# A change to a kernel

A Trainium2 kernel in Tile for eight cores. Each change is traced through the code before it is run; then its result is given, and at the end why.

## The inputs

From the reference program:

~~~python
kernel_name = 'mk_flamingo_gated_d1_seqx_r8_37eb9a'
~~~

The reference program's inputs, by name, type and shape, before any split over the cores:

~~~text
x: bfloat16 [8, 100, 128]
ctx_512: bfloat16 [8, 1444, 64]
g_xattn: bfloat16 [1]
g_ffn: bfloat16 [1]
L0_xattn_Wq: bfloat16 [128, 1024]
L0_xattn_Wk: bfloat16 [64, 1024]
L0_xattn_Wv: bfloat16 [64, 1024]
L0_xattn_Wo: bfloat16 [1024, 128]
L0_xattn_bo: bfloat16 [128]
L0_ffn_w_gate: bfloat16 [352, 128]
L0_ffn_w_up: bfloat16 [352, 128]
L0_ffn_w_down: bfloat16 [128, 352]
~~~

## The kernel

This version passes the check below.

~~~python
import math
from concourse import bass, mybir
from concourse.masks import make_identity
F32 = mybir.dt.float32
BF16 = mybir.dt.bfloat16
F16 = mybir.dt.float16
I32 = mybir.dt.int32
ALU = mybir.AluOpType
ACT = mybir.ActivationFunctionType
AX = mybir.AxisListType
ET = mybir.EngineType
NB, N, D = 8, 100, 128
M, C = 1444, 64
MT, MR = 11, 36
IF = 352
IS = IF // 8
NG_W = 2 * IS + 32
KA = 128
KB = IF // 2 - KA
O_LO, O_G = D + 1, 2 * D + 2
O_A = O_G + 2 * IS
O_B = O_A + 32
PAY = O_B + 32
ALL = ("core_a", "core_b", "hbm")
def input_shard_spec():
    return {
        "x": (ALL, None, None),
        "ctx_512": (ALL, None, None),
        "L0_ffn_w_gate": (ALL, None),
        "L0_ffn_w_up": (ALL, None),
        "L0_ffn_w_down": (ALL, None),
        "L0_xattn_Wv": (None, ALL),
        "L0_xattn_Wo": (ALL, None),
    }
def b3(ap):
    return ap.rearrange("p (b k) -> p b k", k=16)
def kernel(tc, ins, outs):
    nc = tc.nc
    out = outs[0]
    x, ctx = ins["x"], ins["ctx_512"]
    V, S, G, T = nc.vector, nc.scalar, nc.gpsimd, nc.tensor
    with (
        tc.sbuf_pool(name="cst", bufs=1) as cp,
        tc.sbuf_pool(name="wrk", bufs=2) as wp,
        tc.psum_pool(name="ps", bufs=1) as pp,
        tc.manual_schedule(engines={ET.PE, ET.DVE, ET.Activation, ET.Pool, ET.SP}),
    ):
        def sb(shape, dt, name):
            return cp.tile(shape, dt, name=name)
        def ms(shape, dt, name):
            return pp.tile(shape, dt, name=name, tag="ms", bufs=2)
        x_sb = sb([N, D], BF16, "x_sb")
        ctx_c = sb([128, MT, C], BF16, "ctx_c")
        wq = sb([128, 1024], BF16, "wq")
        wk = sb([64, 1024], BF16, "wk")
        wv = sb([64, 128], BF16, "wv")
        wo = sb([128, D], BF16, "wo")
        tl = sb([128, C + 1], BF16, "tl")
        wgd = sb([NG_W, IF // 2], BF16, "wgd")
        gb = sb([128, 2], BF16, "gb")
        bo = sb([N, D], BF16, "bo")
        warm = sb([128, 512], BF16, "warm")
        wkTz = sb([128, 8, 2, 2, C], BF16, "wkTz")
        wv_bd = sb([128, 128], BF16, "wv_bd")
        ctxT = sb([128, 7, 128], BF16, "ctxT")
        ctxa = sb([128, MT, C + 1], BF16, "ctxa")
        NAT = 6
        ats = [sb([128, 832], BF16, f"at{k}") for k in range(NAT)]
        cst = sb([128, 3], F32, "cst")
        nc.sync.dma_start(out=x_sb[:], in_=x[0])
        S.dma_start(out=wq[:, 0:256], in_=ins["L0_xattn_Wq"][:, 0:256])
        S.preload_act_table_set("natural_log_exp_and_others")
        nc.sync.dma_start(out=wk[:, 0:256], in_=ins["L0_xattn_Wk"][:, 0:256])
        nc.sync.dma_start(out=ctx_c[:], in_=ctx[0, 0 : 128 * MT, :].rearrange("(p t) c -> p t c", t=MT))
        V.memset(warm[:], 0.0)
        V.memset(wkTz[:, 0:2], 0.0)
        V.memset(tl[:], 0.0)
        V.memset(wgd[:, D:], 0.0)
        V.memset(tl[0:MR, C : C + 1], 1.0)
        V.memset(tl[64 : 64 + MR, C : C + 1], 1.0)
        V.memset(cst[:, 0:1], 1e-5)
        V.memset(cst[:, 1:2], math.log(1e12))
        nc.sync.dma_start(out=tl[0:MR, 0:C], in_=ctx[0, 128 * MT : M, :])
        nc.sync.dma_start(out=tl[64 : 64 + MR, 0:C], in_=ctx[0, 128 * MT : M, :])
        nc.sync.dma_start(out=wk[:, 256:1024], in_=ins["L0_xattn_Wk"][:, 256:1024])
        nc.sync.dma_start(out=wq[:, 256:1024], in_=ins["L0_xattn_Wq"][:, 256:1024])
        ident = sb([128, 128], BF16, "ident")
        make_identity(nc, ident[:])
        ident16 = sb([128, 128], F16, "ident16")
        G.tensor_copy(out=ident16[:], in_=ident[:])
        V.memset(ctxT[64:128, 5:7, :], 0.0)
        V.memset(wkTz[:, 2:8], 0.0)
        G.memset(ctxa[:, :, C : C + 1], 1.0)
        for k in range(NAT):
            G.memset(ats[k][:, 600:832], 0.0)
        G.tensor_copy(out=ctxa[:, :, 0:C], in_=ctx_c[:])
        nc.sync.dma_start(out=wgd[0:IS, 0:D], in_=ins["L0_ffn_w_gate"][:, :])
        nc.sync.dma_start(out=wgd[IS : 2 * IS, 0:D], in_=ins["L0_ffn_w_up"][:, :])
        nc.sync.dma_start(out=wgd[2 * IS : NG_W, :], in_=ins["L0_ffn_w_down"].rearrange("r (t k) -> (r t) k", t=2))
        nc.sync.dma_start(out=wv[:], in_=ins["L0_xattn_Wv"][:, :])
        nc.sync.dma_start(out=wo[:], in_=ins["L0_xattn_Wo"][:, :])
        G.dma_start(out=gb[:, 0:1], in_=ins["g_xattn"][:].partition_broadcast(128))
        G.dma_start(out=gb[:, 1:2], in_=ins["g_ffn"][:].partition_broadcast(128))
        G.dma_start(out=bo[:], in_=ins["L0_xattn_bo"][:].partition_broadcast(N))
        G.memset(wv_bd[:], 0.0)
        wps = pp.tile([128, 512], F32, name="wps", tag="sc", bufs=2)
        for _ in range(6):
            T.matmul(wps[:], warm[:, 0:128], warm[:], start=True, stop=True)
        def ln_stats(srcs, name):
            k = len(srcs)
            sts = wp.tile([N, 6 * k], F32, name=name + "_st")
            for j, a in enumerate(srcs):
                V.bn_stats(out=sts[:, 6 * j : 6 * j + 6], in_=a)
            mv = wp.tile([N, 2], F32, name=name + "_mv")
            V.bn_aggr(out=mv[:], in_=sts[:])
            ln = wp.tile([N, 1], F32, name=name + "_ln")
            S.activation(out=ln[:], in_=mv[:, 1:2], func=ACT.Ln, bias=cst[0:N, 0:1])
            return mv, ln
        qt = sb([128, 4, 400], F16, "qt")
        xlT = sb([128, N], F16, "xlT")
        st = {}
        vcopy, scopy = V.tensor_copy, S.copy
        mv1, ln1 = ln_stats([x_sb[:]], "l1")
        rstd1 = wp.tile([N, 1], F32, name="rstd1")
        S.activation(out=rstd1[:], in_=ln1[:], func=ACT.Exp, scale=-0.5)
        def wk_tr(p0, p1):
            t = ms([128, 8, C], BF16, "wktp")
            for p in range(p0, p1):
                T.transpose(t[:, p - p0, :], wk[:, 128 * p : 128 * p + 128], ident[0:64, 0:64])
            st["wkt"] = t
        def wk_ev(p0, p1, r, cpy):
            n = p1 - p0
            sl = slice(64 * r, 64 * r + 64)
            cpy(out=wkTz[sl, p0:p1, r], in_=st["wkt"][sl, 0:n, :].unsqueeze(2).to_broadcast([64, n, 2, C]))
        wk_tr(0, 2)
        wk_ev(0, 2, 0, scopy)
        wk_ev(0, 2, 1, scopy)
        xl = sb([N, D], F16, "xl")
        V.tensor_scalar(out=xl[:], in0=x_sb[:], scalar1=mv1[:, 0:1], scalar2=rstd1[:], op0=ALU.subtract, op1=ALU.mult)
        def fill(n):
            for _ in range(n):
                T.matmul(wps[:, 0:128], warm[:, 0:128], warm[:, 0:128], start=True, stop=True)
        fill(2)
        cpp = pp.tile([128, 5, 128], BF16, name="cpp", tag="sc", bufs=2)
        def ctx_tr(g0, g1):
            for g in range(g0, g1):
                T.transpose(cpp[:, g, :], ctx_c[:, 2 * g : 2 * g + 2, :].rearrange("p t c -> p (t c)"), ident[:])
        xlT_p = pp.tile([128, N], F16, name="xlT_p", tag="pv1", bufs=1)
        T.transpose(xlT_p[:], xl[:], ident16[0:N, 0:N])
        vcopy(out=xlT[:], in_=xlT_p[:])
        ctx_tr(0, 1)
        fill(2)
        scopy(out=ctxT[:, 0:1, :], in_=cpp[:, 0:1, :])
        qT0 = sb([128, 2, N], F16, "qT0")
        q0p = [pp.tile([128, N], F32, name=f"q0p{j}", tag=f"pv{j}", bufs=1) for j in range(2)]
        for j in range(2):
            T.matmul(q0p[j][:], wq[:, 128 * j : 128 * j + 128], xlT[:], start=True, stop=True)
            (vcopy, scopy)[j](out=qT0[:, j], in_=q0p[j][:])
        ctx_tr(1, 4)
        qp0 = [ms([128, 2, N], F32, f"qp0{j}") for j in range(2)]
        for j in range(2):
            for r in range(2):
                T.matmul(
                    qp0[j][:, r, :], wkTz[:, j, r].rearrange("p two c -> p (two c)"), qT0[:, j], start=True, stop=True
                )
            (vcopy, scopy)[j](out=qt[:, 0, 200 * j : 200 * j + 200], in_=qp0[j][:].rearrange("p h n -> p (h n)"))
        def ctx_rest():
            ctx_tr(4, 5)
            c2 = pp.tile([128, 2, 128], BF16, name="c2", tag="pv0", bufs=1)
            T.transpose(c2[0:64, 0, :], ctx_c[:, 10, :], ident[:])
            T.transpose(c2[0:64, 1, 0:MR], tl[0:MR, 0:C], ident[0:MR, 0:MR])
            vcopy(out=ctxT[:, 1:5, :], in_=cpp[:, 1:5, :])
            vcopy(out=ctxT[0:64, 5, :], in_=c2[0:64, 0, :])
            vcopy(out=ctxT[64:128, 5, 0:MR], in_=c2[0:64, 1, 0:MR])
            vcopy(out=ctxT[64:128, 6, 64 : 64 + MR], in_=c2[0:64, 1, 0:MR])
        ctx_rest()
        fill(2)
        def q_mm(q):
            t = ms([128, 2, N], F32, "qmp")
            for j in range(2):
                T.matmul(t[:, j, :], wq[:, 256 * q + 128 * j : 256 * q + 128 * j + 128], xlT[:], start=True, stop=True)
            st["qmp"] = t
        def q_ev(q):
            qT = wp.tile([128, 2, N], F16, name="qT")
            vcopy(out=qT[:], in_=st["qmp"][:])
            st["qT"] = qT
        def qt_mm(q):
            t = ms([128, 4, N], F32, "qtp")
            for h in range(4):
                T.matmul(
                    t[:, h, :], wkTz[:, 2 * q + h // 2, h % 2].rearrange("p two c -> p (two c)"), st["qT"][:, h // 2, :],
                    start=True, stop=True,
                )
            st["qtp"] = t
        def qt_ev(q):
            vcopy(out=qt[:, q, :], in_=st["qtp"][:].rearrange("p h n -> p (h n)"))
        NG = 6
        def score(i):
            q, g = divmod(i, NG)
            sc = pp.tile([128, 1024], F32, name="sc", tag="sc", bufs=2)
            T.matmul(sc[:, 112:512], ctxT[0:64, g, :], qt[0:64, q, :], start=True, stop=True)
            if g < 5:
                w = 400
                T.matmul(sc[:, 512:912], ctxT[64:128, g, :], qt[64:128, q, :], start=True, stop=True)
            else:
                w = 200
                T.matmul(sc[:, 512:712], ctxT[64:128, 5, :], qt[64:128, q, 0:200], start=True, stop=False)
                T.matmul(sc[:, 512:712], ctxT[64:128, 6, :], qt[64:128, q, 200:400], start=False, stop=True)
            S.activation(out=ats[i % NAT][:, 0 : 400 + w], in_=sc[:, 112 : 512 + w], func=ACT.Exp, scale=0.125)
        pv = {}
        def pvmm(i):
            q, g = divmod(i, NG)
            at = ats[i % NAT]
            if g == 0:
                pv[q] = [pp.tile([128, 4, C + 1], F32, name=f"pv{r}", tag=f"pv{r}", bufs=1) for r in range(2)]
            for u in range(2):
                t = 2 * g + u
                for h in range(4):
                    for r in range(2):
                        sl = slice(64 * r, 64 * r + 64)
                        if t < MT:
                            o = u * 400 + h * N
                            rhs = ctxa[sl, t, :]
                        else:
                            if h // 2 != r:
                                continue
                            o = 400 + (h % 2) * N
                            rhs = tl[sl, :]
                        T.matmul(
                            pv[q][r][:, h, :], at[sl, o : o + 128], rhs, start=t == 0 and h == 0, stop=t >= MT - 1,
                            skip_group_check=True,
                        )
        xacc = [sb([N, D + 1], F32, f"xacc{k}") for k in range(2)]
        tg = sb([128, 2], F32, "tg")
        def fin_a(q, eng=None):
            sB = wp.tile([N, 4, C + 1], F32, name="sB")
            vcopy(out=sB[:], in_=pv[q][1][0:N])
            s = wp.tile([N, 4, C + 1], F32, name="s")
            V.tensor_tensor(out=s[:], in0=pv[q][0][0:N], in1=sB[:], op=ALU.add)
            rec = wp.tile([N, 4, 1], F32, name="rec")
            V.reciprocal(out=rec[:], in_=s[:, :, C : C + 1])
            on = wp.tile([N, 4, C], F16, name="on")
            (eng or G).tensor_tensor(out=on[:], in0=s[:, :, 0:C], in1=rec[:].to_broadcast([N, 4, C]), op=ALU.mult)
            st["on", q] = on
        def fin_b(q):
            otp = ms([128, 2, N], F16, "otp")
            for j in range(2):
                T.transpose(otp[:, j, :], st["on", q][:, 2 * j : 2 * j + 2].rearrange("p h c -> p (h c)"), ident16[0:N, 0:N])
            st["otp"] = otp
        def fin_be(q):
            ot = sb([128, 2, N], F16, f"ot{q}")
            vcopy(out=ot[:], in_=st["otp"][:])
            st["ot", q] = ot
        def acc_mm(p, ot):
            for k, o in enumerate((0, O_LO)):
                T.matmul(
                    st["acc"][:], ot, wall[:, p, o : o + D + 1], start=p == 0 and k == 0, stop=p == 7 and k == 1,
                    skip_group_check=True,
                )
        def fin_c(q):
            if q == 0:
                st["acc"] = ms([N, D + 1], F32, "acc")
            for j in range(2):
                acc_mm(2 * q + j, st["ot", q][:, j, :])
        def dummy(n):
            t = pp.tile([128, 512], F32, name="dum", tag="sc", bufs=2)
            for _ in range(n):
                T.matmul(t[:], warm[:, 0:128], warm[:], start=True, stop=True)
        def fin_last():
            p0, p1 = pv[3]
            sB, s_, rec, on, ot = [], [], [], [], []
            otp = [ms([128, N], F16, "otl"), pp.tile([128, N], F16, name="otl1", tag="sc", bufs=2)]
            acc = st["acc"]
            for j in range(2):
                hs = slice(2 * j, 2 * j + 2)
                sB.append(wp.tile([N, 2, C + 1], F32, name=f"lsB{j}"))
                scopy(out=sB[j][:], in_=p1[0:N, hs])
            for j in range(2):
                hs = slice(2 * j, 2 * j + 2)
                s_.append(wp.tile([N, 2, C + 1], F32, name=f"ls{j}"))
                V.tensor_tensor(out=s_[j][:], in0=p0[0:N, hs], in1=sB[j][:], op=ALU.add)
            for j in range(2):
                rec.append(wp.tile([N, 2, 1], F32, name=f"lrec{j}"))
                V.reciprocal(out=rec[j][:], in_=s_[j][:, :, C : C + 1])
            for j in range(2):
                on.append(wp.tile([N, 2, C], F16, name=f"lon{j}"))
                V.tensor_tensor(out=on[j][:], in0=s_[j][:, :, 0:C], in1=rec[j][:].to_broadcast([N, 2, C]), op=ALU.mult)
            dummy(4)
            for j in range(2):
                T.transpose(otp[j][:], on[j][:].rearrange("p h c -> p (h c)"), ident16[0:N, 0:N])
            for j in range(2):
                ot.append(wp.tile([128, N], F16, name=f"lot{j}"))
                (scopy, vcopy)[j](out=ot[j][:], in_=otp[j][:])
                acc_mm(6 + j, ot[j][:])
            for o in (slice(0, 64), slice(64, D + 1)):
                V.scalar_tensor_tensor(
                    out=xacc[1][:, o], in0=acc[:, o], scalar=tg[0:N, 0:1], in1=xacc[0][:, o], op0=ALU.mult, op1=ALU.add
                )
        pay = sb([128, PAY], F16, "pay")
        wall = sb([128, NB, PAY], F16, "wall")
        G.memset(pay[:, O_B:PAY], 0.0)
        def wv_tr():
            t = ms([128, C], BF16, "wvtp")
            T.transpose(t[:], wv[:], ident[0:64, 0:64])
            st["wvt"] = t
        def wv_ev():
            for r in range(2):
                sl = slice(64 * r, 64 * r + 64)
                vcopy(out=wv_bd[sl, C * r : C * r + C], in_=st["wvt"][sl])
        def wvo_mm():
            t = ms([128, D], F32, "wvp")
            T.matmul(t[:], wv_bd[:], wo[:], start=True, stop=True)
            st["wvp"] = t
        def wvo_ev():
            sm = sb([128, 1], F32, "sm")
            V.tensor_reduce(out=sm[:], in_=st["wvp"][:], axis=AX.X, op=ALU.add)
            wf = sb([128, D + 1], F32, "wf")
            V.tensor_scalar(out=wf[:, D : D + 1], in0=sm[:], scalar1=1.0 / D, scalar2=None, op0=ALU.mult)
            V.tensor_scalar(out=wf[:, 0:D], in0=st["wvp"][:], scalar1=wf[:, D : D + 1], scalar2=None, op0=ALU.subtract)
            G.tensor_copy(out=pay[:, 0 : D + 1], in_=wf[:])
            G.tensor_tensor(out=pay[:, O_LO : O_LO + D + 1], in0=wf[:], in1=pay[:, 0 : D + 1], op=ALU.subtract)
        def gates():
            e2, e3, e4 = (sb([128, 2], F32, f"e{k}") for k in (2, 3, 4))
            yield S.activation(out=e2[:], in_=gb[:], func=ACT.Exp, scale=2.0)
            yield V.tensor_scalar(out=e3[:], in0=e2[:], scalar1=1.0, scalar2=None, op0=ALU.add)
            yield V.reciprocal(out=e4[:], in_=e3[:])
            yield V.tensor_scalar(out=tg[:], in0=e4[:], scalar1=-2.0, scalar2=1.0, op0=ALU.mult, op1=ALU.add)
            xb = sb([N, D], F32, "xb")
            yield V.scalar_tensor_tensor(out=xb[:], in0=bo[:], scalar=tg[0:N, 0:1], in1=x_sb[:], op0=ALU.mult, op1=ALU.add)
            sx = sb([N, 6], F32, "sx")
            yield V.bn_stats(out=sx[:], in_=xb[:])
            mx = sb([N, 2], F32, "mx")
            yield V.bn_aggr(out=mx[:], in_=sx[:])
            G.tensor_copy(out=xacc[0][:, D : D + 1], in_=mx[:, 0:1])
            yield G.tensor_scalar(out=xacc[0][:, 0:D], in0=xb[:], scalar1=mx[:, 0:1], scalar2=None, op0=ALU.subtract)
        def e2m1(ex, v):
            return V.tensor_scalar(out=ex, in0=v.bitcast(I32), scalar1=0x7F800000, scalar2=None, op0=ALU.bitwise_and)
        def magic(mg, ex):
            return V.tensor_scalar(out=mg, in0=ex.bitcast(F32), scalar1=96.0, scalar2=96.0, op0=ALU.mult, op1=ALU.max)
        def wquant(src, rows, nblk, dst, nm):
            w = nblk * 16
            am, sc, rs, rt = (sb([128, nblk], F32, nm + k) for k in ("am", "sc", "rs", "rt"))
            xn = sb([128, w], F32, nm + "xn")
            ex = sb([128, w], I32, nm + "ex")
            mg, t, qq = (sb([128, w], BF16, nm + k) for k in ("_mg", "_t", "_qq"))
            R = slice(0, rows)
            yield V.tensor_reduce(out=am[R], in_=b3(src), axis=AX.X, op=ALU.max, apply_absolute_value=True)
            yield V.tensor_scalar(out=sc[R], in0=am[R], scalar1=1.0 / 6.0, scalar2=1e-12, op0=ALU.mult, op1=ALU.max)
            yield V.reciprocal(out=rs[R], in_=sc[R])
            yield V.tensor_scalar(out=rt[R], in0=rs[R], scalar1=1.0 - 2.0**-15, scalar2=None, op0=ALU.mult)
            yield G.tensor_tensor(out=b3(xn[R]), in0=b3(src), in1=rt[R].unsqueeze(2).to_broadcast([rows, nblk, 16]), op=ALU.mult)
            yield e2m1(ex[R], xn[R])
            yield magic(mg[R], ex[R])
            yield V.tensor_tensor(out=t[R], in0=xn[R], in1=mg[R], op=ALU.add)
            yield V.tensor_tensor(out=qq[R], in0=t[R], in1=mg[R], op=ALU.subtract)
            yield G.tensor_tensor(out=b3(dst), in0=b3(qq[R]), in1=sc[R].unsqueeze(2).to_broadcast([rows, nblk, 16]), op=ALU.mult)
        wq4 = sb([128, IF // 2], F16, "wq4")
        qg = wquant(wgd[:], NG_W, 11, wq4[0:NG_W], "wg")
        CH = [(0, KA), (KA, KB), (KA + KB, KA), (2 * KA + KB, KB)]
        def wgd_tr():
            t = ms([128, NG_W], F16, "wgta")
            T.transpose(t[:], wq4[0:NG_W, 0:KA], ident16[0:NG_W, 0:NG_W])
            t2 = ms([KB, NG_W], F16, "wgtb")
            T.transpose(t2[:], wq4[0:NG_W, KA : KA + KB], ident16[0:NG_W, 0:NG_W])
            st["wgt"] = t, t2
        def wgd_ev():
            vcopy(out=pay[:, O_G : O_G + NG_W], in_=st["wgt"][0][:])
            vcopy(out=pay[0:KB, O_B : O_B + 32], in_=st["wgt"][1][:, 2 * IS : NG_W])
        mine = sb([N, D], BF16, "mine")
        every = sb([N // 2, NB, 2, D], BF16, "every")
        with tc.collective(replica_groups=[list(range(8))], shared_outs=[wall[:], every[:]], sems=2) as cc:
            s_w, s_o = cc.sems
            inc = {}
            def wsend():
                inc["w"] = cc.remote_dma_broadcast_einops(wall[:], pay[:], remote_sem=s_w, repeat="R p f -> S p R f")
                cc.wait_inc(s_w, inc["w"], acquire=[wall[:]])
            pre, post = {}, {}
            gt = gates()
            nx = lambda *gs: [lambda g=g: next(g) for g in gs]
            def at_pre(i, *fs):
                pre.setdefault(i, []).extend(fs)
            def at_post(i, *fs):
                post.setdefault(i, []).extend(fs)
            at_post(0, lambda: wk_tr(2, 8))
            at_pre(1, lambda: wk_ev(2, 8, 0, vcopy))
            at_post(1, lambda: q_mm(1))
            at_pre(2, lambda: q_ev(1), lambda: wk_ev(2, 8, 1, vcopy))
            at_pre(3, *nx(qg, gt))
            at_post(3, lambda: qt_mm(1), lambda: q_mm(2))
            at_pre(4, lambda: qt_ev(1), lambda: q_ev(2), *nx(qg, gt))
            at_pre(5, *nx(qg, gt))
            at_post(5, wv_tr)
            at_pre(6, wv_ev, *nx(qg, qg, gt))
            at_post(6, lambda: qt_mm(2), lambda: q_mm(3))
            at_pre(7, lambda: qt_ev(2), lambda: q_ev(3), *nx(gt))
            at_pre(8, lambda: fin_a(0), *nx(qg, gt))
            at_pre(9, *nx(qg, gt, qg))
            at_post(9, lambda: qt_mm(3), wvo_mm)
            at_pre(10, lambda: qt_ev(3), *nx(qg, gt, qg))
            at_pre(11, wvo_ev)
            at_post(11, lambda: fin_b(0))
            at_pre(12, lambda: fin_be(0))
            at_post(13, wgd_tr)
            at_pre(14, wgd_ev, wsend, lambda: fin_a(1))
            at_post(17, lambda: fin_b(1))
            at_pre(18, lambda: fin_be(1))
            at_post(19, lambda: fin_c(0))
            at_pre(20, lambda: fin_a(2, V))
            at_post(20, lambda: fin_c(1))
            at_post(21, lambda: fin_b(2))
            at_pre(22, lambda: fin_be(2))
            at_post(22, lambda: fin_c(2))
            pend = []
            NI = 4 * NG
            for i in range(NI):
                score(i)
                pend.append(i)
                for f in pre.get(i, []):
                    f()
                n = 0
                while pend and n < 2:
                    lag = 4 if pend[0] % NG == 0 and pend[0] else 2
                    if i < pend[0] + lag:
                        break
                    pvmm(pend.pop(0))
                    n += 1
                for f in post.get(i, []):
                    f()
            for k in pend:
                pvmm(k)
            fin_last()
            xc = xacc[1]
            H2 = [slice(0, 64), slice(64, 128)]
            sq = sb([N, D], F32, "sq")
            ss = sb([N, 1], F32, "ss")
            S.activation(out=sq[:], in_=xc[:, 0:D], func=ACT.Square, accum_out=ss[:])
            ln2, r12, rstd2 = (sb([N, 1], F32, k) for k in ("ln2", "r12", "rstd2"))
            S.activation(out=ln2[:], in_=ss[:], func=ACT.Ln, scale=1.0 / D, bias=cst[0:N, 0:1])
            S.activation(out=r12[:], in_=ln2[:], func=ACT.Exp, scale=-0.5, bias=cst[0:N, 1:2])
            S.activation(out=rstd2[:], in_=ln2[:], func=ACT.Exp, scale=-0.5)
            S.preload_act_table_set("silu_and_others")
            x1 = sb([N, D], F32, "x1")
            G.tensor_scalar(out=x1[:], in0=xc[:, 0:D], scalar1=xc[:, D : D + 1], scalar2=None, op0=ALU.add)
            class Q:
                def __init__(z, src, dst, nblk, nm):
                    w = nblk * 16
                    z.src, z.dst = src, dst
                    z.am, z.sc, z.rs, z.s2 = (sb([N, nblk], F32, nm + k) for k in ("am", "sc", "rs", "s2"))
                    z.xn = sb([N, w], F32, nm + "xn")
                    z.ex = sb([N, w], I32, nm + "ex")
                    z.mg, z.t, z.q = (sb([N, w], BF16, nm + k) for k in ("_mg", "_t", "_qq"))
                    z.bc = lambda a: a.unsqueeze(2).to_broadcast([N, nblk, 16])
                    z.dsc = z.sc
                def red(z):
                    V.tensor_reduce(out=z.am[:], in_=b3(z.src), axis=AX.X, op=ALU.max, apply_absolute_value=True)
                def scl(z, clamp):
                    V.tensor_scalar(out=z.sc[:], in0=z.am[:], scalar1=1.0 / 6.0, scalar2=clamp, op0=ALU.mult, op1=ALU.max)
                def rcp(z):
                    V.reciprocal(out=z.rs[:], in_=z.sc[:])
                def rsc(z, r):
                    V.tensor_scalar(out=z.s2[:], in0=z.sc[:], scalar1=r, scalar2=None, op0=ALU.mult)
                    z.dsc = z.s2
                def nrm(z, e=V):
                    e.tensor_tensor(out=b3(z.xn[:]), in0=b3(z.src), in1=z.bc(z.rs[:]), op=ALU.mult)
                def exp2(z):
                    e2m1(z.ex[:], z.xn[:])
                def mag(z):
                    magic(z.mg[:], z.ex[:])
                def r1(z):
                    V.tensor_tensor(out=z.t[:], in0=z.xn[:], in1=z.mg[:], op=ALU.add)
                def r2(z):
                    V.tensor_tensor(out=z.q[:], in0=z.t[:], in1=z.mg[:], op=ALU.subtract)
                def out(z):
                    V.tensor_tensor(out=b3(z.dst), in0=b3(z.q[:]), in1=z.bc(z.dsc[:]), op=ALU.mult)
            xq = sb([N, D], F16, "xq")
            xam, x6, xrs, xs2 = (sb([N, 8], F32, f"x{k}") for k in ("am", "six", "rs", "s2"))
            qs = [Q(xc[:, o], xq[:, o], 4, f"xq{k}") for k, o in enumerate(H2)]
            for k, z in enumerate(qs):
                b = slice(4 * k, 4 * k + 4)
                z.am, z.rs, z.dsc = xam[:, b], xrs[:, b], xs2[:, b]
                z.red()
            V.tensor_scalar(out=x6[:], in0=xam[:], scalar1=1.0 / 6.0, scalar2=1e-30, op0=ALU.mult, op1=ALU.max)
            V.reciprocal(out=xrs[:], in_=x6[:])
            for z in qs:
                V.scalar_tensor_tensor(
                    out=b3(z.xn[:]), in0=z.bc(z.rs[:]), scalar=r12[:], in1=b3(z.src), op0=ALU.min, op1=ALU.mult
                )
            for z in qs:
                z.exp2()
            V.tensor_scalar(out=xs2[:], in0=x6[:], scalar1=rstd2[:], scalar2=1e-12, op0=ALU.mult, op1=ALU.max)
            for step in (Q.mag, Q.r1, Q.r2, Q.out):
                for z in qs:
                    step(z)
            dummy(9)
            xqp = ms([128, N], F16, "xqp")
            T.transpose(xqp[:], xq[:], ident16[0:N, 0:N])
            xqT = sb([128, N], F16, "xqT")
            vcopy(out=xqT[:], in_=xqp[:])
            hq = sb([N, IF], BF16, "hq")
            hT = sb([128, 4, N], BF16, "hT")
            hh = sb([N, IF], F32, "hh")
            sg = sb([N, IF], F32, "sg")
            wgv = wall[:, :, O_G : O_G + IS]
            wuv = wall[:, :, O_G + IS : O_A]
            def rcols(v, k):
                return v[:, 4 * k : 4 * k + 4, :]
            gpa = [pp.tile([N, 4, IS], F32, name=f"gp{k}", tag=f"pv{k}", bufs=1) for k in range(2)]
            upa = [ms([N, 4, IS], F32, f"up{k}") for k in range(2)]
            fl = lambda a: a[:].rearrange("p r j -> p (r j)")
            for k in range(2):
                T.matmul(gpa[k][:], xqT[:], rcols(wgv, k), start=True, stop=True)
            for k in range(2):
                T.matmul(upa[k][:], xqT[:], rcols(wuv, k), start=True, stop=True)
            HV = [slice(0, 176), slice(176, 352)]
            for k, o in enumerate(HV):
                S.activation(out=sg[:, o], in_=fl(gpa[k]), func=ACT.Silu)
            for k, o in enumerate(HV):
                V.tensor_tensor(out=hh[:, o], in0=sg[:, o], in1=fl(upa[k]), op=ALU.mult)
            ham, h6, hrs = (sb([N, 22], F32, f"h{k}") for k in ("am", "six", "rs"))
            qs = [Q(hh[:, o], hq[:, o], 11, f"h{k}") for k, o in enumerate(HV)]
            for k, z in enumerate(qs):
                b = slice(11 * k, 11 * k + 11)
                z.am, z.rs, z.dsc = ham[:, b], hrs[:, b], h6[:, b]
                z.red()
            V.tensor_scalar(out=h6[:], in0=ham[:], scalar1=1.0 / 6.0, scalar2=1e-12, op0=ALU.mult, op1=ALU.max)
            V.reciprocal(out=hrs[:], in_=h6[:])
            qs[0].nrm()
            qs[1].nrm(G)
            for step in (Q.exp2, Q.mag, Q.r1, Q.r2, Q.out):
                for z in qs:
                    step(z)
            dummy(10)
            for k, (o, w) in enumerate(CH):
                hp = pp.tile([128, N], BF16, name=f"hp{k}", tag=("pv0", "pv1", "sc", "sc")[k], bufs=(1, 1, 2, 2)[k])
                T.transpose(hp[0:w, :], hq[:, o : o + w], ident[0:N, 0:N])
                (scopy, scopy, vcopy, scopy)[k](out=hT[0:w, k], in_=hp[0:w, :])
            dp = ms([N, NB, 16], F32, "dp")
            for k, (o, w) in enumerate(CH):
                ob = (O_A, O_B)[k % 2]
                wdv = wall[0:w, :, ob : ob + 32].rearrange("p r (d t) -> p r d t", t=2)[:, :, :, k // 2]
                T.matmul(dp[:], hT[0:w, k, :], wdv, start=k == 0, stop=k == 3)
            V.scalar_tensor_tensor(out=mine[:], in0=dp[:].rearrange("p r d -> p (r d)"), scalar=tg[0:N, 1:2], in1=x1[:], op0=ALU.mult, op1=ALU.add)
            inc["o"] = cc.remote_dma_broadcast_einops(every[:], mine[:], remote_sem=s_o, repeat="R (p t) f -> S p R t f", sizes={"t": 2})
            cc.wait_inc(s_o, inc["o"], acquire=[every[:]])
        nc.sync.dma_start(out=out.rearrange("r (p t) f -> p r (t f)", t=2), in_=every[:].rearrange("p r t f -> p r (t f)"))
~~~

## The check

Each version is built for the chip and then run in the instruction-level simulator with its race detector on. The run must end, and the outputs must be finite and agree with the reference within bounds. A version can fail by a data race, a semaphore race, a deadlock, NaN or inf, wrong values, a read of memory that it has not written, or a refusal by the build. The simulator fills memory that was never written with NaN and refuses most reads of bytes that still belong to an earlier tile. Tile gives a tile its slot at its first write; tiles of one tag take their slots in the order in which the code first writes them, while other ready work may be reordered; a deadlock over slots is found when the kernel is built.

## Change 1, to the kernel above

~~~diff
--- before.py
+++ after.py
@@ -45,8 +45,11 @@
         tc.psum_pool(name="ps", bufs=1) as pp,
         tc.manual_schedule(engines={ET.PE, ET.DVE, ET.Activation, ET.Pool, ET.SP}),
     ):
+        tiles = {}
         def sb(shape, dt, name):
-            return cp.tile(shape, dt, name=name)
+            if name not in tiles:
+                tiles[name] = cp.tile(shape, dt, name=name)
+            return tiles[name]
         def ms(shape, dt, name):
             return pp.tile(shape, dt, name=name, tag="ms", bufs=2)
         x_sb = sb([N, D], BF16, "x_sb")
@@ -232,11 +235,15 @@
                         )
         xacc = [sb([N, D + 1], F32, f"xacc{k}") for k in range(2)]
         tg = sb([128, 2], F32, "tg")
+        rsum = sb([N, 16], F32, "rsum")
+        ones = sb([N, 1], BF16, "ones")
+        G.memset(ones[:], 1.0)
         def fin_a(q, eng=None):
             sB = wp.tile([N, 4, C + 1], F32, name="sB")
             vcopy(out=sB[:], in_=pv[q][1][0:N])
             s = wp.tile([N, 4, C + 1], F32, name="s")
             V.tensor_tensor(out=s[:], in0=pv[q][0][0:N], in1=sB[:], op=ALU.add)
+            G.tensor_copy(out=rsum[:, 4 * q : 4 * q + 4], in_=s[:, :, C])
             rec = wp.tile([N, 4, 1], F32, name="rec")
             V.reciprocal(out=rec[:], in_=s[:, :, C : C + 1])
             on = wp.tile([N, 4, C], F16, name="on")
@@ -279,6 +286,7 @@
                 hs = slice(2 * j, 2 * j + 2)
                 s_.append(wp.tile([N, 2, C + 1], F32, name=f"ls{j}"))
                 V.tensor_tensor(out=s_[j][:], in0=p0[0:N, hs], in1=sB[j][:], op=ALU.add)
+                G.tensor_copy(out=rsum[:, 12 + 2 * j : 14 + 2 * j], in_=s_[j][:, :, C])
             for j in range(2):
                 rec.append(wp.tile([N, 2, 1], F32, name=f"lrec{j}"))
                 V.reciprocal(out=rec[j][:], in_=s_[j][:, :, C : C + 1])
@@ -292,6 +300,7 @@
                 ot.append(wp.tile([128, N], F16, name=f"lot{j}"))
                 (scopy, vcopy)[j](out=ot[j][:], in_=otp[j][:])
                 acc_mm(6 + j, ot[j][:])
+        def x1_ev(acc):
             for o in (slice(0, 64), slice(64, D + 1)):
                 V.scalar_tensor_tensor(
                     out=xacc[1][:, o], in0=acc[:, o], scalar=tg[0:N, 0:1], in1=xacc[0][:, o], op0=ALU.mult, op1=ALU.add
@@ -429,18 +438,6 @@
             for k in pend:
                 pvmm(k)
             fin_last()
-            xc = xacc[1]
-            H2 = [slice(0, 64), slice(64, 128)]
-            sq = sb([N, D], F32, "sq")
-            ss = sb([N, 1], F32, "ss")
-            S.activation(out=sq[:], in_=xc[:, 0:D], func=ACT.Square, accum_out=ss[:])
-            ln2, r12, rstd2 = (sb([N, 1], F32, k) for k in ("ln2", "r12", "rstd2"))
-            S.activation(out=ln2[:], in_=ss[:], func=ACT.Ln, scale=1.0 / D, bias=cst[0:N, 0:1])
-            S.activation(out=r12[:], in_=ln2[:], func=ACT.Exp, scale=-0.5, bias=cst[0:N, 1:2])
-            S.activation(out=rstd2[:], in_=ln2[:], func=ACT.Exp, scale=-0.5)
-            S.preload_act_table_set("silu_and_others")
-            x1 = sb([N, D], F32, "x1")
-            G.tensor_scalar(out=x1[:], in0=xc[:, 0:D], scalar1=xc[:, D : D + 1], scalar2=None, op0=ALU.add)
             class Q:
                 def __init__(z, src, dst, nblk, nm):
                     w = nblk * 16
@@ -472,74 +469,158 @@
                     V.tensor_tensor(out=z.q[:], in0=z.t[:], in1=z.mg[:], op=ALU.subtract)
                 def out(z):
                     V.tensor_tensor(out=b3(z.dst), in0=b3(z.q[:]), in1=z.bc(z.dsc[:]), op=ALU.mult)
-            xq = sb([N, D], F16, "xq")
-            xam, x6, xrs, xs2 = (sb([N, 8], F32, f"x{k}") for k in ("am", "six", "rs", "s2"))
-            qs = [Q(xc[:, o], xq[:, o], 4, f"xq{k}") for k, o in enumerate(H2)]
-            for k, z in enumerate(qs):
-                b = slice(4 * k, 4 * k + 4)
-                z.am, z.rs, z.dsc = xam[:, b], xrs[:, b], xs2[:, b]
-                z.red()
-            V.tensor_scalar(out=x6[:], in0=xam[:], scalar1=1.0 / 6.0, scalar2=1e-30, op0=ALU.mult, op1=ALU.max)
-            V.reciprocal(out=xrs[:], in_=x6[:])
-            for z in qs:
-                V.scalar_tensor_tensor(
-                    out=b3(z.xn[:]), in0=z.bc(z.rs[:]), scalar=r12[:], in1=b3(z.src), op0=ALU.min, op1=ALU.mult
-                )
-            for z in qs:
-                z.exp2()
-            V.tensor_scalar(out=xs2[:], in0=x6[:], scalar1=rstd2[:], scalar2=1e-12, op0=ALU.mult, op1=ALU.max)
-            for step in (Q.mag, Q.r1, Q.r2, Q.out):
+            def ffn(acc, mid, load, late):
+                x1_ev(acc)
+                xc = xacc[1]
+                H2 = [slice(0, 64), slice(64, 128)]
+                sq = sb([N, D], F32, "sq")
+                ss = sb([N, 1], F32, "ss")
+                S.activation(out=sq[:], in_=xc[:, 0:D], func=ACT.Square, accum_out=ss[:])
+                ln2, r12, rstd2 = (sb([N, 1], F32, k) for k in ("ln2", "r12", "rstd2"))
+                S.activation(out=ln2[:], in_=ss[:], func=ACT.Ln, scale=1.0 / D, bias=cst[0:N, 0:1])
+                S.activation(out=r12[:], in_=ln2[:], func=ACT.Exp, scale=-0.5, bias=cst[0:N, 1:2])
+                S.activation(out=rstd2[:], in_=ln2[:], func=ACT.Exp, scale=-0.5)
+                S.preload_act_table_set("silu_and_others")
+                x1 = sb([N, D], F32, "x1")
+                G.tensor_scalar(out=x1[:], in0=xc[:, 0:D], scalar1=xc[:, D : D + 1], scalar2=None, op0=ALU.add)
+                xq = sb([N, D], F16, "xq")
+                xam, x6, xrs, xs2 = (sb([N, 8], F32, f"x{k}") for k in ("am", "six", "rs", "s2"))
+                qs = [Q(xc[:, o], xq[:, o], 4, f"xq{k}") for k, o in enumerate(H2)]
+                for k, z in enumerate(qs):
+                    b = slice(4 * k, 4 * k + 4)
+                    z.am, z.rs, z.dsc = xam[:, b], xrs[:, b], xs2[:, b]
+                    z.red()
+                V.tensor_scalar(out=x6[:], in0=xam[:], scalar1=1.0 / 6.0, scalar2=1e-30, op0=ALU.mult, op1=ALU.max)
+                V.reciprocal(out=xrs[:], in_=x6[:])
                 for z in qs:
-                    step(z)
-            dummy(9)
-            xqp = ms([128, N], F16, "xqp")
-            T.transpose(xqp[:], xq[:], ident16[0:N, 0:N])
-            xqT = sb([128, N], F16, "xqT")
-            vcopy(out=xqT[:], in_=xqp[:])
-            hq = sb([N, IF], BF16, "hq")
-            hT = sb([128, 4, N], BF16, "hT")
-            hh = sb([N, IF], F32, "hh")
-            sg = sb([N, IF], F32, "sg")
-            wgv = wall[:, :, O_G : O_G + IS]
-            wuv = wall[:, :, O_G + IS : O_A]
-            def rcols(v, k):
-                return v[:, 4 * k : 4 * k + 4, :]
-            gpa = [pp.tile([N, 4, IS], F32, name=f"gp{k}", tag=f"pv{k}", bufs=1) for k in range(2)]
-            upa = [ms([N, 4, IS], F32, f"up{k}") for k in range(2)]
-            fl = lambda a: a[:].rearrange("p r j -> p (r j)")
-            for k in range(2):
-                T.matmul(gpa[k][:], xqT[:], rcols(wgv, k), start=True, stop=True)
-            for k in range(2):
-                T.matmul(upa[k][:], xqT[:], rcols(wuv, k), start=True, stop=True)
-            HV = [slice(0, 176), slice(176, 352)]
-            for k, o in enumerate(HV):
-                S.activation(out=sg[:, o], in_=fl(gpa[k]), func=ACT.Silu)
-            for k, o in enumerate(HV):
-                V.tensor_tensor(out=hh[:, o], in0=sg[:, o], in1=fl(upa[k]), op=ALU.mult)
-            ham, h6, hrs = (sb([N, 22], F32, f"h{k}") for k in ("am", "six", "rs"))
-            qs = [Q(hh[:, o], hq[:, o], 11, f"h{k}") for k, o in enumerate(HV)]
-            for k, z in enumerate(qs):
-                b = slice(11 * k, 11 * k + 11)
-                z.am, z.rs, z.dsc = ham[:, b], hrs[:, b], h6[:, b]
-                z.red()
-            V.tensor_scalar(out=h6[:], in0=ham[:], scalar1=1.0 / 6.0, scalar2=1e-12, op0=ALU.mult, op1=ALU.max)
-            V.reciprocal(out=hrs[:], in_=h6[:])
-            qs[0].nrm()
-            qs[1].nrm(G)
-            for step in (Q.exp2, Q.mag, Q.r1, Q.r2, Q.out):
+                    V.scalar_tensor_tensor(
+                        out=b3(z.xn[:]), in0=z.bc(z.rs[:]), scalar=r12[:], in1=b3(z.src), op0=ALU.min, op1=ALU.mult
+                    )
                 for z in qs:
-                    step(z)
-            dummy(10)
-            for k, (o, w) in enumerate(CH):
-                hp = pp.tile([128, N], BF16, name=f"hp{k}", tag=("pv0", "pv1", "sc", "sc")[k], bufs=(1, 1, 2, 2)[k])
-                T.transpose(hp[0:w, :], hq[:, o : o + w], ident[0:N, 0:N])
-                (scopy, scopy, vcopy, scopy)[k](out=hT[0:w, k], in_=hp[0:w, :])
-            dp = ms([N, NB, 16], F32, "dp")
-            for k, (o, w) in enumerate(CH):
-                ob = (O_A, O_B)[k % 2]
-                wdv = wall[0:w, :, ob : ob + 32].rearrange("p r (d t) -> p r d t", t=2)[:, :, :, k // 2]
-                T.matmul(dp[:], hT[0:w, k, :], wdv, start=k == 0, stop=k == 3)
-            V.scalar_tensor_tensor(out=mine[:], in0=dp[:].rearrange("p r d -> p (r d)"), scalar=tg[0:N, 1:2], in1=x1[:], op0=ALU.mult, op1=ALU.add)
+                    z.exp2()
+                V.tensor_scalar(out=xs2[:], in0=x6[:], scalar1=rstd2[:], scalar2=1e-12, op0=ALU.mult, op1=ALU.max)
+                for step in (Q.mag, Q.r1, Q.r2, Q.out):
+                    for z in qs:
+                        step(z)
+                mid()
+                xqp = ms([128, N], F16, "xqp")
+                T.transpose(xqp[:], xq[:], ident16[0:N, 0:N])
+                xqT = sb([128, N], F16, "xqT")
+                vcopy(out=xqT[:], in_=xqp[:])
+                hq = sb([N, IF], BF16, "hq")
+                hT = sb([128, 4, N], BF16, "hT")
+                hh = sb([N, IF], F32, "hh")
+                sg = sb([N, IF], F32, "sg")
+                wgv = wall[:, :, O_G : O_G + IS]
+                wuv = wall[:, :, O_G + IS : O_A]
+                def rcols(v, k):
+                    return v[:, 4 * k : 4 * k + 4, :]
+                gpa = [pp.tile([N, 4, IS], F32, name=f"gp{k}", tag=f"pv{k}", bufs=1) for k in range(2)]
+                upa = [ms([N, 4, IS], F32, f"up{k}") for k in range(2)]
+                fl = lambda a: a[:].rearrange("p r j -> p (r j)")
+                for k in range(2):
+                    T.matmul(gpa[k][:], xqT[:], rcols(wgv, k), start=True, stop=True)
+                for k in range(2):
+                    T.matmul(upa[k][:], xqT[:], rcols(wuv, k), start=True, stop=True)
+                HV = [slice(0, 176), slice(176, 352)]
+                for k, o in enumerate(HV):
+                    S.activation(out=sg[:, o], in_=fl(gpa[k]), func=ACT.Silu)
+                load()
+                for k, o in enumerate(HV):
+                    V.tensor_tensor(out=hh[:, o], in0=sg[:, o], in1=fl(upa[k]), op=ALU.mult)
+                ham, h6, hrs = (sb([N, 22], F32, f"h{k}") for k in ("am", "six", "rs"))
+                qs = [Q(hh[:, o], hq[:, o], 11, f"h{k}") for k, o in enumerate(HV)]
+                for k, z in enumerate(qs):
+                    b = slice(11 * k, 11 * k + 11)
+                    z.am, z.rs, z.dsc = ham[:, b], hrs[:, b], h6[:, b]
+                    z.red()
+                V.tensor_scalar(out=h6[:], in0=ham[:], scalar1=1.0 / 6.0, scalar2=1e-12, op0=ALU.mult, op1=ALU.max)
+                V.reciprocal(out=hrs[:], in_=h6[:])
+                qs[0].nrm()
+                qs[1].nrm(G)
+                for step in (Q.exp2, Q.mag, Q.r1, Q.r2, Q.out):
+                    for z in qs:
+                        step(z)
+                late()
+                for k, (o, w) in enumerate(CH):
+                    hp = pp.tile([128, N], BF16, name=f"hp{k}", tag=("pv0", "pv1", "sc", "sc")[k], bufs=(1, 1, 2, 2)[k])
+                    T.transpose(hp[0:w, :], hq[:, o : o + w], ident[0:N, 0:N])
+                    (scopy, scopy, vcopy, scopy)[k](out=hT[0:w, k], in_=hp[0:w, :])
+                dp = ms([N, NB, 16], F32, "dp")
+                for k, (o, w) in enumerate(CH):
+                    ob = (O_A, O_B)[k % 2]
+                    wdv = wall[0:w, :, ob : ob + 32].rearrange("p r (d t) -> p r d t", t=2)[:, :, :, k // 2]
+                    T.matmul(dp[:], hT[0:w, k, :], wdv, start=k == 0, stop=k == 3)
+                V.scalar_tensor_tensor(out=mine[:], in0=dp[:].rearrange("p r d -> p (r d)"), scalar=tg[0:N, 1:2], in1=x1[:], op0=ALU.mult, op1=ALU.add)
+            flag = {}
+            def mid():
+                cl = sb([N, 16], F32, "cl")
+                bad = sb([N, 16], BF16, "bad")
+                G.tensor_scalar(out=cl[:], in0=rsum[:], scalar1=1e-20, scalar2=1e20, op0=ALU.max, op1=ALU.min)
+                V.tensor_tensor(out=bad[:], in0=cl[:], in1=rsum[:], op=ALU.not_equal)
+                dummy(9)
+                fp = pp.tile([1, 16], F32, name="fp", tag="sc", bufs=2)
+                T.matmul(fp[:], ones[:], bad[:], start=True, stop=True)
+                flag["p"] = fp
+            def load():
+                fi = sb([1, 1], I32, "fi")
+                with nc.allow_low_precision("count of at most 1600"):
+                    V.tensor_reduce(out=fi[:], in_=flag["p"][:], axis=AX.X, op=ALU.add)
+                flag["v"] = nc.values_load(fi[0:1, 0:1], min_val=0, max_val=1600)
+            none = lambda: None
+            ffn(st["acc"], mid, load, lambda: dummy(10))
+            with tc.If(flag["v"] != 0, preferred_fallthrough_block=False):
+                onf = sb([N, 16 * C], F16, "onf")
+                p_a = sb([N, 768], BF16, "p_a")
+                p_b = sb([N, 676], BF16, "p_b")
+                pT = sb([128, 12, N], BF16, "pT")
+                qf = qt[:].rearrange("p q n -> p (q n)")
+                fo = ctxT[:].rearrange("p g m -> p (g m)")
+                with tc.For_i(0, 16, 1) as h:
+                    sa = pp.tile([N, 1024], F32, name="sa", tag="sc", bufs=2)
+                    sbb = pp.tile([N, 1024], F32, name="sbb", tag="sc", bufs=2)
+                    qh = sb([128, N], F16, "fqh")
+                    vcopy(out=qh[:], in_=qf[:, bass.ds(h * N, N)])
+                    for dst, rows, w in ((sa, slice(0, 64), 768), (sbb, slice(64, 128), 676)):
+                        for o in (0, 512):
+                            e = min(o + 512, w)
+                            T.matmul(dst[:, o:e], qh[rows, :], fo[rows, o:e], start=True, stop=True)
+                    mx = sb([N, 3], F32, "fmx")
+                    V.tensor_reduce(out=mx[:, 0:1], in_=sa[:, 0:768], axis=AX.X, op=ALU.max)
+                    V.tensor_reduce(out=mx[:, 1:2], in_=sbb[:, 0:676], axis=AX.X, op=ALU.max)
+                    V.tensor_reduce(out=mx[:, 2:3], in_=mx[:, 0:2], axis=AX.X, op=ALU.max)
+                    nb = sb([N, 1], F32, "fnb")
+                    V.tensor_scalar(out=nb[:], in0=mx[:, 2:3], scalar1=-0.125, scalar2=None, op0=ALU.mult)
+                    S.activation(out=p_a[:], in_=sa[:, 0:768], func=ACT.Exp, scale=0.125, bias=nb[:])
+                    S.activation(out=p_b[:], in_=sbb[:, 0:676], func=ACT.Exp, scale=0.125, bias=nb[:])
+                    ch = [(p_a, 128 * g, 128, ctxa[:, 2 * g, :]) for g in range(6)]
+                    ch += [(p_b, 128 * g, 128, ctxa[:, 2 * g + 1, :]) for g in range(5)]
+                    ch += [(p_b, 640, MR, tl[0:MR, :])]
+                    for hf in range(2):
+                        t = ms([128, 6, N], BF16, "ftp")
+                        for k in range(6):
+                            src, o, w, _ = ch[6 * hf + k]
+                            T.transpose(t[0:w, k, :], src[:, o : o + w], ident[0:N, 0:N])
+                        if hf:
+                            vcopy(out=pT[:, 6:11, :], in_=t[:, 0:5, :])
+                            vcopy(out=pT[0:MR, 11, :], in_=t[0:MR, 5, :])
+                        else:
+                            vcopy(out=pT[:, 0:6, :], in_=t[:])
+                    po = pp.tile([N, C + 1], F32, name="po", tag="pv0", bufs=1)
+                    for k, (_, _, w, rhs) in enumerate(ch):
+                        T.matmul(po[:], pT[0:w, k, :], rhs, start=k == 0, stop=k == 11)
+                    fr = sb([N, 1], F32, "ffr")
+                    V.reciprocal(out=fr[:], in_=po[:, C : C + 1])
+                    V.tensor_scalar(out=onf[:, bass.ds(h * C, C)], in0=po[:, 0:C], scalar1=fr[:], scalar2=None, op0=ALU.mult)
+                st["acc"] = pp.tile([N, D + 1], F32, name="facc", tag="pv1", bufs=1)
+                S.preload_act_table_set("natural_log_exp_and_others")
+                for p in range(8):
+                    t = ms([128, N], F16, "fot")
+                    T.transpose(t[:], onf[:, 128 * p : 128 * p + 128], ident16[0:N, 0:N])
+                    fot = sb([128, N], F16, f"fot{p % 2}")
+                    vcopy(out=fot[:], in_=t[:])
+                    acc_mm(p, fot[:])
+                ffn(st["acc"], none, none, none)
             inc["o"] = cc.remote_dma_broadcast_einops(every[:], mine[:], remote_sem=s_o, repeat="R (p t) f -> S p R t f", sizes={"t": 2})
             cc.wait_inc(s_o, inc["o"], acquire=[every[:]])
         nc.sync.dma_start(out=out.rearrange("r (p t) f -> p r (t f)", t=2), in_=every[:].rearrange("p r t f -> p r (t f)"))
~~~

### Trace

1. Hunks in order.
   - `sb` becomes memoised by name, so every `sb` tile in pool `cst` is touched.
   - New SBUF tiles are `rsum` [100,16] F32 and `ones` [100,1] BF16. `fin_a` and `fin_last` gain a Pool copy of column `C` of `s` into `rsum`.
   - The tail of `fin_last` becomes `x1_ev(acc)`.
   - The FFN becomes `ffn(acc, mid, load, late)`. `mid` computes `cl`, `bad` and PSUM tile `fp` (tag `sc`). `load` reduces `fp` to `fi` and loads a register.
   - A new `tc.If` holds a 16-trip `tc.For_i` (tags `sc`, `ms`, `pv0`), a projection (tag `pv1`, `ms`) and a second `ffn`. The broadcast of `mine` stays after it.

2. Does memoising merge two tiles that used to be separate?
   - The generated names are `wgam`, `wgsc`, `wgrs`, `wgrt` and the rest of that set, then `xq0am`, `xq1xn`, `h0am`, `h1_qq`.
   - The shared statistics are `xam`, `xsix`, `xrs`, `xs2`, `ham`, `hsix`, `hrs`. The gates use `e2`, `e3`, `e4`, `mx`, `sx`, `xb`.
   - The loop uses `fmx`, `fnb`, `ffr`, `fqh`, which differ from `mx`. `ot{q}` and `fot{p % 2}` differ as well.
   - No name is used twice with different shapes on the first pass. Only the second `ffn` reuses names, each with the same shape and dtype.
   - Without the memo, the second pass would make second tiles under one-buffer tags. With it, the second pass is an ordinary rewrite, ordered by Tile's access history.

3. Is every column of `rsum` written before `mid` reads it? `fin_a(q)` writes `4*q : 4*q+4`, which is 0:4, 4:8 and 8:12 for q = 0, 1, 2, called at 8, 14 and 20. `fin_last` writes `12+2*j : 14+2*j`, which is 12:14 and 14:16. All 16 columns on 100 partitions are covered. The source is `s` or `s_[j]` in SBUF, so Pool may read it; the Trainium skill's PSUM page bars Pool only from PSUM. `s[:, :, C]` is [100,4] and `s_[j][:, :, C]` is [100,2], matching the outputs. `wp` has two buffers, and the Pool read becomes one more accessor before `s` is released.

4. Removed lines: `x1_ev` was the tail of `fin_last` and is now the first call in `ffn`. The value passed is `st["acc"]`, set by `fin_c(0)`. The `acc = st["acc"]` left in `fin_last` is unused. The statistics, `x1` and the quantiser all follow `x1_ev`, so the `xacc[1]` order is unchanged.

5. `mid` operands.
   - `cl` is max 1e-20 then min 1e20 of `rsum`, on Pool, SBUF to SBUF. `bad` is a comparison of two FP32 tiles that both start at partition 0, so the cross-quadrant Vector hang does not apply.
   - The matmul has `ones` [100,1] stationary and `bad` [100,16] moving, both BF16, giving `fp` [1,16] F32 in one bank with start and stop. `ones` gets `G.memset(ones[:], 1.0)` long before.
   - Clamping returns the same FP32 bits for any in-range sum, so `bad` is 0 for ordinary sums. The largest count is 16 × 100 = 1600, the stated `max_val`.
   - The I32 reduction output is wrapped in `allow_low_precision`, and counts up to 1600 are exact in FP32.

6. Could `fp` jam the two `sc` slots? The order of first writes is: `dum` of `fin_last`, `otl1`, `dum` of `mid`, `fp`, `dum` of `late`, `hp2`, `hp3`. `otl1` is released by the `vcopy` into `ot[1]`, before `x1_ev`, so `fp` can take that slot. The `late` dummy takes the slot of the finished `mid` dummy. `hp2` needs `fp` released, which is the `tensor_reduce` in `load`, earlier on Vector than anything waiting on `hp2`. `hp3` needs the `late` dummy, which no one reads. No cycle forms.

7. Does `values_load` create a cycle?
   - Each engine that loads waits for `fi`. `fi` needs Vector's reduce, which needs `fp`, which needs PE after `bad`, which needs Pool's `cl`.
   - PE issues `fp` before `xqp`, `gpa` and `upa`, hence before its load. Pool issues `x1` and `cl` before its load. ACT has its two Silu operations before the load and nothing in the chain needs ACT after it. Vector's reduce precedes its own load.
   - The chain runs only backwards in program order, so it ends.

8. `ms` slots: `acc` holds one until `x1_ev`; `xqp` may then use either slot. `up0` and `up1` take both after `vcopy(out=xqT...)` frees `xqp`, and `dp` waits for the two `hh` products. That closes without a loop.

9. The `If` body must build even when skipped. Loop PSUM tiles:
   - `sa` and `sbb` are 4 KiB each, two banks apiece in the two `sc` slots. Matmul pieces are 0:512 and 512:768 or 512:676, each inside one bank.
   - `ftp` is 6 × 100 × 2 = 1200 B, `po` 260 B, `facc` 516 B, each within a bank.
   - `hp0` and `hp1` are read by `scopy` before the branch, so `pv0` and `pv1` are free on entry. `gp0` and `gp1` in the second `ffn` follow the last reads of `po` and `facc`.

10. Loop indices and contents.
   - `qf` has 1600 columns; h = 0 reads 0:100, h = 7 reads 700:800, h = 15 reads 1500:1600. `onf` has 1024 columns; the last trip writes 960:1024.
   - `fo` has 896 columns; rows 0:64 read 0:768, groups 0 to 5, all written. Rows 64:128 read 0:676, that is groups 0 to 4 and the first 36 of group 5, written by `ctxT[64:128, 5, 0:MR]`.
   - Chunk g of `p_a` pairs with `ctxa[:, 2g, :]`, t = 10 at g = 5. `p_b` pairs with t = 2g+1 up to 9, then 640:676 with `tl[0:MR, :]`. That is 704 + 704 + 36 = 1444 keys.
   - `pT` row 11 is written and read on 36 partitions only.

11. Dtypes: `ftp` is BF16 from BF16 with `ident`; `fot` is F16 from F16 with `ident16`; `acc_mm` multiplies F16 by F16 `wall`. Stationary rows 0:64 and 64:128 match the moving rows, and the two halves write different banks, so no row-tile collision arises. Heads 2p and 2p+1 sit in columns 128p, matching `acc_mm(2 * q + j, ...)`.

12. Does Exp in the loop run under the Silu table, since `natural_log_exp_and_others` is preloaded only after the loop? The Trainium skill's page on activation tables says a back-end pass puts a load before every activation that needs one. The preload is then a matter of timing. The question matters only when the branch is taken.

13. Collective: the branch contains no remote send, so cores may differ in taking it. `wall` was acquired by `wait_inc(s_w, ...)` at step 14 of the main loop, before the branch reads it. `mine` is written before the branch and perhaps again inside; the broadcast follows both. A peer's early write into `every` meets no local access before `wait_inc(s_o, ...)`.

14. Space: the branch adds 2048 + 1536 + 1352 + 2400 B and small tiles, against a kernel whose largest tiles are a few KiB. No SBUF limit is near.

15. Weighing. The ordinary path adds only a check on sums that keeps every earlier value, and the fallback path recomputes the same attention with a maximum subtracted. The riskiest new access is `flag["p"]` read in `load` while `sc` slots rotate; the reduce precedes `hp2`, which closes it. What remains is the builder's handling of `values_load`, `If` and a nested `For_i` under the manual schedule, whose code is not printed. The forecast is a pass, with a build refusal as the main residue.

Verdict before the run: it passes the check (chance of passing: 75 in 100).

### Result

The version passed the check.

## Why change 1 passed

A near version was refused by the build:

~~~text
AssertionError: tensor_tensor on nc.gpsimd: not_equal with in0 dt.float32, in1 dt.float32 and out dt.bfloat16 has no Pool-engine datapath: with a floating-point out the Pool engine runs only pow, or add, subtract and mult on floating-point inputs (neuron-cc: NCC_IBIR766 "the Pool engine only supports pow/add/subtract/mult for float TensorTensor", or NCC_IXCG966 / NCC_IXCG083 when in0 is a 32- or 64-bit integer); use nc.vector.tensor_tensor
~~~

From that version to this one:

~~~diff
--- before.py
+++ after.py
@@ -558,5 +558,5 @@
                 bad = sb([N, 16], BF16, "bad")
                 G.tensor_scalar(out=cl[:], in0=rsum[:], scalar1=1e-20, scalar2=1e20, op0=ALU.max, op1=ALU.min)
-                G.tensor_tensor(out=bad[:], in0=cl[:], in1=rsum[:], op=ALU.not_equal)
+                V.tensor_tensor(out=bad[:], in0=cl[:], in1=rsum[:], op=ALU.not_equal)
                 dummy(9)
                 fp = pp.tile([1, 16], F32, name="fp", tag="sc", bufs=2)
@@ -580,8 +580,10 @@
                     sa = pp.tile([N, 1024], F32, name="sa", tag="sc", bufs=2)
                     sbb = pp.tile([N, 1024], F32, name="sbb", tag="sc", bufs=2)
+                    qh = sb([128, N], F16, "fqh")
+                    vcopy(out=qh[:], in_=qf[:, bass.ds(h * N, N)])
                     for dst, rows, w in ((sa, slice(0, 64), 768), (sbb, slice(64, 128), 676)):
                         for o in (0, 512):
                             e = min(o + 512, w)
-                            T.matmul(dst[:, o:e], qf[rows, bass.ds(h * N, N)], fo[rows, o:e], start=True, stop=True)
+                            T.matmul(dst[:, o:e], qh[rows, :], fo[rows, o:e], start=True, stop=True)
                     mx = sb([N, 3], F32, "fmx")
                     V.tensor_reduce(out=mx[:, 0:1], in_=sa[:, 0:768], axis=AX.X, op=ALU.max)
~~~

The easiest place to break is the engine of the comparison in `mid`. The rule comes from the near version's message: with a floating-point output, `tensor_tensor` on Pool runs only pow, or add, subtract and mult on floating-point inputs. The near version issued `G.tensor_tensor(out=bad[:], in0=cl[:], in1=rsum[:], op=ALU.not_equal)` with F32 inputs and BF16 `bad`, so the build refused it. This version writes `V.tensor_tensor(out=bad[:], ...)`, as the message advises. The second hunk, which copies one head's columns of `qf` into `fqh` before the matmuls, is not what the message reports, and nothing printed tells whether the earlier operand would have built. The two-sided clamp that makes `cl` stays on Pool as `G.tensor_scalar`, and the build accepted it.

The other risks close in the code. All 16 columns of `rsum` are written by `fin_a` for q = 0, 1, 2 and by `fin_last` before `mid`. The slot of `fp` is freed by the `tensor_reduce` in `load`, ahead of `hp2`. The register load waits only on work issued earlier on each engine. The collective sends stay outside the `If`, and the send of `mine` follows both passes of `ffn`. The memoised `sb` lets the second `ffn` rewrite the tiles of the first.

The arm is built, but whether the check's inputs ever raise the flag is not shown, so its values are not run as far as the page tells. The simulator pass settles nothing about the chip.

The trace in hindsight. The forecast was right. Steps 3, 6, 7 and 13 carry it: `rsum` coverage, the `sc` slots, the register load and the collective. Step 10 is false in its count: "704 + 704 + 36 = 1444 keys" should be 768 (six chunks of `p_a`) + 640 (five of `p_b`) + 36; the total is right. Step 5 checked shapes, dtypes and start partitions of the comparison, but not whether its engine can run `not_equal`, the rule that the near version's message reports. Step 2 is false where it says that only the second `ffn` reuses names: the loop over `p` in the arm asks for `fot0` and `fot1` four times each, with the same shape and dtype, so no harm follows. The result settles the doubt in step 15 about `values_load`, `If` and the nested `For_i`: they build. It does not show the arm's arithmetic, so steps 10 to 12 stay unconfirmed by a run.

To carry over. When a change adds a comparison of floating-point tiles, check that the chosen engine has that operation for those dtypes: the build refuses `not_equal` as a `tensor_tensor` on Pool with a floating-point output, and Vector takes it.
